# Reordered attention step: the third score unit issued before the value product, and the denominator transpose moved one place later in the order of probability-transpose fills

A Trainium2 kernel in raw Bass, reviewed for correctness before it was run.

## The reference

~~~python
import numpy as np
import jax
import jax.numpy as jnp
def _softmax(x, axis=-1):
    return jax.nn.softmax(x, axis=axis)
def _gelu(x):
    return jax.nn.gelu(x, approximate=True)
def _silu(x):
    return jax.nn.silu(x)
def _sigmoid(x):
    return jax.nn.sigmoid(x)
def _layernorm(x, axis=-1, eps=1e-05):
    m = jnp.mean(x, axis=axis, keepdims=True)
    v = jnp.var(x, axis=axis, keepdims=True)
    return (x - m) / jnp.sqrt(v + eps)
def _scatter_add(tgt, idx, src, axis=0):
    return tgt.at[idx].add(src)
def _segment_sum(src, seg, n):
    return jax.ops.segment_sum(src, seg, n)
kernel_name = 'mk_prb_d1_jaxref_r4_65530d'
def setup_inputs(seed: int=0):
    np.random.seed(seed)
    _w = jnp.asarray
    def _L0_attn_setup():
        import jax, jax.numpy as jnp
        import numpy as np
        B, S, D_MODEL, N_HEADS = (2, 512, 512, 16)
        HEAD_DIM = D_MODEL // N_HEADS
        ROPE_BASE = 10000.0
        def _rope_cos_sin(seq_len, head_dim, dtype):
            inv_freq = 1.0 / ROPE_BASE ** (jnp.arange(0, head_dim, 2, dtype=jnp.float32) / head_dim)
            t = jnp.arange(seq_len, dtype=jnp.float32)
            freqs = jnp.outer(t, inv_freq)
            emb = jnp.concatenate([freqs, freqs], axis=-1)
            return (jnp.cos(emb).astype(dtype), jnp.sin(emb).astype(dtype))
        def _rotate_half(x):
            half = x.shape[-1] // 2
            return jnp.concatenate([-x[..., half:], x[..., :half]], axis=-1)
        def _apply_rope(q, k):
            cos, sin = _rope_cos_sin(q.shape[2], q.shape[3], q.dtype)
            cos = cos[None, None]
            sin = sin[None, None]
            q = q * cos + _rotate_half(q) * sin
            k = k * cos + _rotate_half(k) * sin
            return (q, k)
        key = jax.random.key(seed)
        kx, kq, kk, kv, ko = jax.random.split(key, 5)
        s = 1.0 / np.sqrt(D_MODEL)
        return {'x': jax.random.normal(kx, (B, S, D_MODEL), dtype=jnp.float32), 'Wq': jax.random.normal(kq, (D_MODEL, D_MODEL), dtype=jnp.float32) * s, 'Wk': jax.random.normal(kk, (D_MODEL, D_MODEL), dtype=jnp.float32) * s, 'Wv': jax.random.normal(kv, (D_MODEL, D_MODEL), dtype=jnp.float32) * s, 'Wo': jax.random.normal(ko, (D_MODEL, D_MODEL), dtype=jnp.float32) * s}
    _L0_attn_in = _L0_attn_setup()
    def _L0_ffn_setup():
        import jax, jax.numpy as jnp
        import numpy as np
        NUM_EXPERTS_PER_TOK = 2
        key = jax.random.key(seed)
        k1, k2, k3, k4 = jax.random.split(key, 4)
        B, S, D, O, E = (4, 512, 512, 512, 8)
        x = jax.random.normal(k1, (B, S, D), dtype=jnp.float32)
        gate_w = jax.random.normal(k2, (E, D), dtype=jnp.float32) * (1.0 / np.sqrt(D))
        expert_w = jax.random.normal(k3, (E, O, D), dtype=jnp.float32) * (1.0 / np.sqrt(D))
        expert_b = jax.random.normal(k4, (E, O), dtype=jnp.float32) * 0.01
        return {'x': x, 'gate_w': gate_w, 'expert_w': expert_w, 'expert_b': expert_b}
    _L0_ffn_in = _L0_ffn_setup()
    _d = {'L0_attn_x': _L0_attn_in['x'], 'L0_attn_Wq': _L0_attn_in['Wq'], 'L0_attn_Wk': _L0_attn_in['Wk'], 'L0_attn_Wv': _L0_attn_in['Wv'], 'L0_attn_Wo': _L0_attn_in['Wo'], 'L0_ffn_gate_w': _L0_ffn_in['gate_w'], 'L0_ffn_expert_w': _L0_ffn_in['expert_w'], 'L0_ffn_expert_b': _L0_ffn_in['expert_b']}
    _x0 = _d['L0_attn_x']
    _d['L0_attn_x'] = jax.random.normal(jax.random.fold_in(jax.random.key(seed), 1), (8, 512, 512), dtype=_x0.dtype)
    del _x0
    return _d
def reference(L0_attn_x, L0_attn_Wq, L0_attn_Wk, L0_attn_Wv, L0_attn_Wo, L0_ffn_gate_w, L0_ffn_expert_w, L0_ffn_expert_b):
    def _L0_attn_ref(x, Wq, Wk, Wv, Wo):
        import jax, jax.numpy as jnp
        import numpy as np
        B, S, D_MODEL, N_HEADS = (2, 512, 512, 16)
        HEAD_DIM = D_MODEL // N_HEADS
        ROPE_BASE = 10000.0
        def _rope_cos_sin(seq_len, head_dim, dtype):
            inv_freq = 1.0 / ROPE_BASE ** (jnp.arange(0, head_dim, 2, dtype=jnp.float32) / head_dim)
            t = jnp.arange(seq_len, dtype=jnp.float32)
            freqs = jnp.outer(t, inv_freq)
            emb = jnp.concatenate([freqs, freqs], axis=-1)
            return (jnp.cos(emb).astype(dtype), jnp.sin(emb).astype(dtype))
        def _rotate_half(x):
            half = x.shape[-1] // 2
            return jnp.concatenate([-x[..., half:], x[..., :half]], axis=-1)
        def _apply_rope(q, k):
            cos, sin = _rope_cos_sin(q.shape[2], q.shape[3], q.dtype)
            cos = cos[None, None]
            sin = sin[None, None]
            q = q * cos + _rotate_half(q) * sin
            k = k * cos + _rotate_half(k) * sin
            return (q, k)
        bsz, seq_len, _ = x.shape
        def proj(W):
            return (x @ W.T).reshape(bsz, seq_len, N_HEADS, HEAD_DIM).transpose(0, 2, 1, 3)
        q, k, v = (proj(Wq), proj(Wk), proj(Wv))
        q, k = _apply_rope(q, k)
        scores = jnp.einsum('bhqd,bhkd->bhqk', q, k) / jnp.sqrt(jnp.float32(HEAD_DIM)).astype(x.dtype)
        causal = jnp.tril(jnp.ones((seq_len, seq_len), dtype=bool))
        scores = jnp.where(causal[None, None], scores, jnp.finfo(scores.dtype).min)
        attn = jax.nn.softmax(scores, axis=-1)
        out = jnp.einsum('bhqk,bhkd->bhqd', attn, v)
        out = out.transpose(0, 2, 1, 3).reshape(bsz, seq_len, D_MODEL)
        return out @ Wo.T
    def _L0_ffn_ref(x, gate_w, expert_w, expert_b):
        import jax, jax.numpy as jnp
        import numpy as np
        NUM_EXPERTS_PER_TOK = 2
        B, S, D = x.shape
        xf = x.reshape(B * S, D)
        gate_logits = xf @ gate_w.T
        top_vals, top_idx = jax.lax.top_k(gate_logits, NUM_EXPERTS_PER_TOK)
        w = jax.nn.softmax(top_vals.astype(jnp.float32), axis=-1).astype(x.dtype)
        y_all = jnp.einsum('td,eod->teo', xf, expert_w) + expert_b[None, :, :]
        y_sel = jnp.take_along_axis(y_all, top_idx[:, :, None], axis=1)
        out = jnp.sum(y_sel * w[:, :, None], axis=1)
        return out.reshape(B, S, -1)
    x = L0_attn_x
    xn = _layernorm(x, axis=-1)
    x = x + _L0_attn_ref(xn, L0_attn_Wq, L0_attn_Wk, L0_attn_Wv, L0_attn_Wo) + _L0_ffn_ref(xn, L0_ffn_gate_w, L0_ffn_expert_w, L0_ffn_expert_b)
    return x
_drawn_inputs = setup_inputs
def setup_inputs(seed=0):
    import zlib
    import numpy as np
    out = dict(_drawn_inputs(seed))
    spreads = {}
    factors = {'L0_ffn_expert_b': 8.0}
    for name, (base, spread) in spreads.items():
        noise = np.random.default_rng([zlib.crc32(name.encode()), seed]).standard_normal(out[name].shape)
        drawn = base * np.exp(spread * noise) if base else spread * noise
        out[name] = jnp.asarray(drawn.astype(out[name].dtype))
    for name, factor in factors.items():
        out[name] = (out[name] * factor).astype(out[name].dtype)
    return out
~~~

## The kernel before

This version passed the check below.

Parts that the change does not touch are left out, as marked.

~~~python
import numpy as np
import concourse.bass as bass
from concourse import mybir
F32 = mybir.dt.float32
F16 = mybir.dt.float16
BF16 = mybir.dt.bfloat16
I32 = mybir.dt.int32
ALU = mybir.AluOpType
ACT = mybir.ActivationFunctionType
AX = mybir.AxisListType
P = 128
EXP_ONE = 1 << 23
EPS = 1e-5
LOG_X = 11
LOG_W = 14
LOG_V = 20
MASKED = -3.0e38
class Steps:
    def __init__(self, engine, sem):
        self.engine, self.sem, self.n, self.before = engine, sem, 0, 0
    def link(self, ins, wait=None):
        self.n += 1
# ... lines 23 to 31 left out
def moe_attention_layer(nc, x, w_all, gate, bias, trig, small, out):
    B, S, D = x.shape
    NM = w_all.shape[0]
    E = gate.shape[2]
    NQ = NM - E
    C = D // P
    J = S // P
    T = B * S
    NT = T // P
    NTILE = -(-(2 * NT + E - 1) // 4) * 4
    NCOL = E * NT + 8
    HG = 4
    G = D // P
    HD = P // HG
    N = B * G
# ... lines 47 to 49 left out
    xn_rows = nc.dram_tensor("xn_rows", (T, 2 * D), F16, kind="Internal").ap()
    slot_table = nc.dram_tensor("slot_table", (P * NCOL, 1), I32, kind="Internal").ap()
    qk_rows = nc.dram_tensor("qk_rows", (2, 2, P, 2, S), F16, kind="Internal").ap()
    y_rows = nc.dram_tensor("y_rows", (NTILE * P, D), F32, kind="Internal").ap()
# ... lines 54 to 157 left out
    psum = nc.alloc_psum_tensor("psum", [P, 8, 512], F32)
    banks = [psum[:, i, :] for i in range(8)]
    def s_banks(u):
        return psum[:, BANK_S + 2 * u:BANK_S + 2 * u + 2, :]
    def half(bank):
        return banks[bank].bitcast(F16)
    def sem(name):
        return nc.alloc_semaphore(name)
# ... lines 166 to 186 left out
    v_summed, v_read, factors_done = sem("v_summed"), sem("v_read"), sem("factors_done")
    scores_done, shift_done, exp_done, pt_turned = (sem(n) for n in ("scores_done", "shift_done", "exp_done", "pt_turned"))
    pt_copied = [sem(f"pt_copied{u}") for u in range(2)]
    rden_done, pv_done, o_read, o_hi, o_lo = (sem(n) for n in ("rden_done", "pv_done", "o_read", "o_hi", "o_lo"))
    wo_done, wo_read, sum_done = (sem(n) for n in ("wo_done", "wo_read", "sum_done"))
# ... lines 192 to 195 left out
    BANK_XT, BANK_GATE, BANK_RANK = 0, 4, 6
    def scale_ops(dve, own, m, at=None):
        own.link(dve.tensor_scalar(expo[:, m].bitcast(F32), amax_all[:, m if at is None else at], 2.0 ** -60, None, ALU.max))
        own.link(dve.tensor_scalar(expo[:, m], expo[:, m], 0x7F800000, None, ALU.bitwise_and))
        own.link(dve.tensor_scalar(up[:, m], expo[:, m], -1.0, float((254 + LOG_W) * EXP_ONE), ALU.mult, ALU.add))
        return dve.tensor_scalar(down[:, m], expo[:, m], float(-(LOG_W + LOG_X) * EXP_ONE), None, ALU.add)
    def wait_apart(engine, on, value):
        engine.wait_ge(on, value)
        engine.sem_inc(waited_apart, 1)
    def fresh(engine, value):
        r = engine.alloc_register()
        engine.reg_mov(r, value)
        return engine.snap(r, min_val=1, max_val=B - 2)
    GM = NM
    BANK_S, BANK_PT, BANK_MISC = 0, 4, 6
    BANK_Q, BANK_O = BANK_MISC, BANK_MISC + 1
    UNITS = 2 * J
    PT_FILLS = 13
    FILL_R = 2
    def fill(n, a):
        return PT_FILLS * n + a - 3
    def fills(k):
        return {7: (0, 1), 0: (3,), 1: (4,), 2: (5,), 3: (6,), 4: (7, 8), 5: (9, 10), 6: (11, 12)}[k]
    BY_ACT = (1, FILL_R, 6, 8, 10, 12)
    def pt_bank(g, a):
        return (PT_FILLS * g + a - 3) % 2
    def fills_up_to(bank, b, g, a):
        return b * (G * PT_FILLS // 2) + (PT_FILLS * g + a - 3 - bank) // 2 + 1
    def two_on(b, g):
        if g + 2 < G:
            return b, g + 2
        return None if isinstance(b, int) and b == B - 1 else (b + 1, g + 2 - G)
    def part(k, a):
        i, pair = k // 2, k % 2
        n = i + 1
        if len(fills(k)) == 1:
            return ([(2 * pair + h, j, (h * n + j) * P) for h in range(2) for j in range(n)],
                    lambda bank: bank[:, 0:2 * n * P].rearrange("p (h j t) -> p h j t", h=2, j=n),
                    pT[:, 2 * pair:2 * pair + 2, 0:n, i * P:(i + 1) * P])
        h = 2 * pair + fills(k).index(a)
        return ([(h, j, j * P) for j in range(n)],
                lambda bank: bank[:, 0:n * P].rearrange("p (j t) -> p j t", j=n),
                pT[:, h, 0:n, i * P:(i + 1) * P])
    block = nc.Block()
    with block:
        @block.sync
        def _(sp):
            sp.dma_start(small_sb[:], small).then_inc(const_in, 16)
            sp.dma_start(gate_f[:], gate).then_inc(gate_in, 16)
            def load(b, u, first=False):
                if not first:
                    sp.wait_ge(xn_done, b - 1)
                sp.dma_start(x_in[u][:], x_v[bass.ds(b, 1)].rearrange("b p j d -> p (b j) d")).then_inc(x_loaded[u], 16)
                if not first:
                    sp.wait_ge(w_lo_done, b)
                sp.dma_start(w_in[u][:], w_all[bass.ds(b, 1)].rearrange("b p c d -> p (b c) d")).then_inc(w_loaded[u], 16)
# ... lines 252 to 290 left out
            sp.wait_ge(y_done, NTILE)
            def store_qk(what, b, g, first=False):
                n, u = G * b + g, g % 2
                wait_apart(sp, qk_lo, 2 * n + what + 1)
                if not first:
                    wait_apart(sp, (q_stacked, k_stacked)[what][u], 16 * 4 * (b * (G // 2) + g // 2))
                sp.dma_start(qk_rows[u, what], qk_hl[what][:]).then_inc(qk_stored[what], 16)
            def stack(what, b, g, first=False):
                stacks, done, order = ((q_stack, q_stacked, (0, 1, 0, 1)), (k_stack, k_stacked, (0, 0, 1, 1)))[what]
                n, u = G * b + g, g % 2
                wait_apart(sp, qk_stored[what], 16 * (n + 1))
                if not first:
                    wait_apart(sp, scores_done, UNITS * (n - 1))
                for place_no, half_no in enumerate(order):
# ... lines 305 to 343 left out
        def _(pool):
# ... lines 345 to 358 left out
            for u in range(2):
                last = pool.iota(token_no[u][:], [[P, J]], base=u * S, channel_multiplier=1)
                own.link(last) if u == 0 else last.then_inc(consts_made, 1)
            pool.wait_ge(amax_done, 1)
            pool.partition_all_reduce(amax_all[:, GM:GM + 1], amax[:, GM:GM + 1], P, bass.bass_isa.ReduceOp.max)\
# ... lines 364 to 397 left out
            pool.wait_ge(w_lo_done, NM + 1)
            def gather(s, u, turn, first=False):
                col = pool.value_load(exp_col[0:1, 1, bass.ds(s, 1)], min_val=0, max_val=NCOL - 1)
                if not first:
# ... lines 402 to 422 left out
            def low_o(n, u, g):
                pool.wait_ge(o_hi, n + 1)
                pool.tensor_tensor(o_hl[u][:, g, 1, :], o_sb[:], o_hl[u][:, g, 0, :], ALU.subtract).then_inc(o_lo, 1)
            def gather_y(w, u, first=False):
                if not first:
                    pool.wait_ge(sum_done, w - 1)
                own.link(pool.tensor_copy(idx_y[u][:], slots[:, :, bass.ds(w, 1)].rearrange("p k w -> p (k w)")), wait_apart)
                for k in range(2):
                    pool.indirect_dma_start(y_in[u][:, k, :], None, y_rows, bass.IndirectOffsetOnAxis(ap=idx_y[u][:, k:k + 1], axis=0))\
                        .then_inc(y_back[u], 16)
            def attention_step(b, u, g, prev=True, sums=True):
                n, ahead = G * b + g, two_on(b, g)
                if ahead:
# ... lines 436 to 452 left out
            for g in range(G):
                attention_step(0, 0, g, prev=g > 0, sums=False)
            for w in range(2):
                gather_y(w, w, True)
# ... lines 457 to 469 left out
        def _(act):
            act.wait_ge(scale_done, 1)
            act.activation(gate_hl[:, :, 0:E], gate_f[:], ACT.Identity, scale=up[:, GM:GM + 1].bitcast(F32)).then_inc(w_hi_done, 1)
            def batch(b, u, half_b, first=False):
                act.wait_ge(var_done, b + 1)
                act.activation(std[:], var_eps[:], ACT.Sqrt).then_inc(std_done, 1)
                act.wait_ge(xn_done, b + 1)
                if not first:
                    act.wait_ge(xn_stored[u], 16 * half_b)
                    act.wait_ge(xt_done, J * (b - 1))
# ... lines 480 to 495 left out
            for m in range(E, NM):
                act.wait_ge(scale_done, m + 2)
                act.activation(w_att[:, m - E, 0, :, :], wq_in[m % 2][:], ACT.Identity,
                               scale=up[:, m:m + 1].bitcast(F32)).then_inc(w_hi_done, 1)
            def copy_xgT(s, u, first=False):
                act.wait_ge(xg_turned, s + 1)
                if not first:
                    act.wait_ge(y_done, s - 1)
                act.activation(x_gT[u][:], half(u).rearrange("p (c t) -> p c t", t=P), ACT.Copy).then_inc(xgT_copied, 1)
# ... lines 505 to 507 left out
            with act.Fori(1, NTILE // 2) as i:
                for u in range(2):
                    copy_xgT(2 * i + u, u)
            def high_qk(what, n, first=False):
                act.wait_ge(qk_roped, 2 * n + what + 1)
                if not first:
                    act.wait_ge(qk_stored[what], 16 * n)
                act.activation(qk_hl[what][:, 0, :], plain[what][:], ACT.Copy).then_inc(qk_hi, 1)
            def take_v(n, g, prev):
                act.wait_ge(v_summed, n + 1)
                if prev:
                    act.wait_ge(pv_done, n - 1)
                act.activation(v_sb[g % 2][:], banks[BANK_O][:].rearrange("p (j d) -> p j d", j=J), ACT.Copy,
                               scale=2.0 ** -LOG_V).then_inc(v_read, 1)
            def exps(b, g, k, free=True):
                n, i, pair = G * b + g, k // 2, k % 2
                W = (i + 1) * P
                act.wait_ge(shift_done, UNITS * n + k + 1)
                if free:
                    act.wait_ge(pt_turned, (fill(n, fills(k - 2)[-1]) if k >= 2 else fill(n, fills(7)[-1]) if k == 1
                                            else fill(n - 1, fills(6)[-1])) + 1)
                for h in range(2):
                    last = act.activation(p_sb[k % 2][:, h, 0:W], banks[BANK_S + 2 * (k % 2) + h][:, 0:W], ACT.Exp,
                                          bias=shift[:, k % 2, h:h + 1], scale=factors[:, 0:1],
                                          accum_out=den[g % 2][:, i, 2 * pair + h:2 * pair + h + 1])
                last.then_inc(exp_done, 1)
            def copy_pt(b, g, k, a):
                n = G * b + g
                bank = pt_bank(g, a)
                act.wait_ge(pt_turned, fill(n, a) + 1)
                _, view, to = part(k, a)
                act.activation(to, view(banks[BANK_PT + bank]), ACT.Copy).then_inc(pt_copied[bank], 1)
            def high_o(n, u, g):
                act.activation(o_hl[u][:, g, 0, :], o_sb[:], ACT.Copy).then_inc(o_hi, 1)
            def attention_step(b, u, g, prev=True, nxt=True):
                n = G * b + g
                exps(b, g, 0, prev)
                if prev:
                    copy_pt(b, g, 7, 1)
                exps(b, g, 1, prev)
                if prev:
                    bank = pt_bank(g, FILL_R)
                    act.wait_ge(pt_turned, fill(n, FILL_R) + 1)
                    if not (isinstance(n, int) and n == 1):
                        act.wait_ge(o_lo, n - 1)
                    act.activation(o_sb[:], banks[BANK_PT + bank][:], ACT.Copy).then_inc(pt_copied[bank], 1)
                exps(b, g, 2)
                if prev:
                    act.wait_ge(o_read, n)
                    if g == 1 and not (isinstance(b, int) and b < 2):
                        act.wait_ge(wo_done, J * (b - 1))
                    high_o(n - 1, u if g else 1 - u, (g - 1) % G)
                exps(b, g, 3)
                if two_on(b, g):
                    high_qk(0, n + 2)
                exps(b, g, 4)
                if prev:
                    act.wait_ge(pv_done, n)
                copy_pt(b, g, 3, 6)
                exps(b, g, 5)
                if two_on(b, g):
                    high_qk(1, n + 2)
                copy_pt(b, g, 4, 8)
                exps(b, g, 6)
                copy_pt(b, g, 5, 10)
                exps(b, g, 7)
                copy_pt(b, g, 6, 12)
                if nxt:
                    take_v(n + 1, g + 1, prev)
            act.wait_ge(y_scaled, NTILE)
            for n in range(2):
                for what in range(2):
                    high_qk(what, n, n == 0)
            take_v(0, 0, False)
            act.wait_ge(factors_done, 1)
            for g in range(G):
                attention_step(0, 0, g, prev=g > 0)
            with act.Fori(0, B // 2 - 1) as i:
                for u in range(2):
                    for g in range(G):
                        attention_step(2 * i + 1 + u, 1 - u, g)
            for g in range(G):
                attention_step(B - 1, 1, g, nxt=g < G - 1)
            copy_pt(B, 0, 7, 1)
            bank = pt_bank(0, FILL_R)
            act.wait_ge(pt_turned, fill(N, FILL_R) + 1)
            act.wait_ge(o_lo, N - 1)
            act.activation(o_sb[:], banks[BANK_PT + bank][:], ACT.Copy).then_inc(pt_copied[bank], 1)
            act.wait_ge(o_read, N)
            high_o(N - 1, 1, G - 1)
        @block.tensor
        def _(pe):
            pe.wait_ge(consts_made, 1)
            def ranks(b, v, first=False):
                bank = banks[BANK_RANK + v]
                pe.wait_ge(chosen_done, b + 1)
                if not first:
                    pe.wait_ge(rank_read, b - 1)
                for j in range(J + 1):
                    o = bank[:, j * E:(j + 1) * E]
                    for k in range(j + (j < J)):
                        now = pe.matmul(o, before16[:] if k == j else ones16[:], chosen[:, k * E:(k + 1) * E],
                                        start=k == 0, stop=k == min(j, J - 1))
                now.then_inc(rank_done, 1)
            def turn_x(b, u, first=False):
                pe.wait_ge(x_lo_done, b + 1)
                for j in range(J):
                    if not first:
                        pe.wait_ge(xT_copied, J * (b - 1) + j + 1)
                    for c in range(2 * C):
                        now = pe.transpose(half(BANK_XT + j)[:, c * P:(c + 1) * P],
                                           x_hl[u][:, j, c // C, c % C * P:(c % C + 1) * P], ident16[:])
                    now.then_inc(xt_done, 1)
            def gate_logits(b, v, first=False):
                bank = banks[BANK_GATE + v]
                pe.wait_ge(xT_copied, J * (b + 1))
                if not first:
                    pe.wait_ge(logit_read, b - 1)
                for j in range(J):
                    toks = bass.ds(b * S + j * P, P)
                    o = bank[:, j * 2 * E:(j + 1) * 2 * E]
                    pe.matmul(o, xT[:, 0, toks], gate_hl[:, 0, :], start=True, stop=False)
                    for c in range(C):
                        pe.matmul(o[:, 0:E], xT[:, C + c, toks], gate_hl[:, c, 0:E], start=False, stop=False)
                    for c in range(1, C):
                        now = pe.matmul(o, xT[:, c, toks], gate_hl[:, c, :], start=False, stop=c == C - 1)
                now.then_inc(gate_done, 1)
            turn_x(0, 0, True)
# ... lines 636 to 651 left out
            ranks(B - 1, 1)
            def turn_xg(s, u4, u2, turn, first=False):
                pe.wait_ge(gathered[u4], 16 * (turn + 1))
                if not first:
                    pe.wait_ge(xgT_copied, s - 1)
                for c in range(2 * C):
                    now = pe.transpose(half(u2)[:, c * P:(c + 1) * P], x_g[u4][:, c * P:(c + 1) * P], ident16[:])
                now.then_inc(xg_turned, 1)
            def expert(s, u, first=False):
                e = pe.value_load(exp_col[0:1, 0, bass.ds(s, 1)], min_val=0, max_val=E - 1)
                pe.wait_ge(xgT_copied, s + 1)
                if not first:
                    pe.wait_ge(y_scaled, s - 1)
                n = 0
# ... lines 666 to 685 left out
                expert(s, s % 2)
            def scores(b, g, k, free=True):
                n, i, pair = G * b + g, k // 2, k % 2
                W = (i + 1) * P
                if free:
                    pe.wait_ge(exp_done, UNITS * n + k - 1)
                for h in range(2):
                    o, head = banks[BANK_S + 2 * (k % 2) + h], 2 * pair + h
                    pe.matmul(o[:, 0:W], q_stack[g % 2][:, head, i * P:(i + 1) * P], k_stack[g % 2][:, head, 0:W],
                              start=True, stop=False)
                    last = pe.matmul(o[:, W - P:W], ident16[:], causal[:], start=False, stop=True)
                last.then_inc(scores_done, 1)
            def turn_p(b, g, k):
                n = G * b + g
                pe.wait_ge(exp_done, UNITS * (n - 1 if k == 7 else n) + k + 1)
                for a in fills(k):
                    bank = pt_bank(g, a)
                    wait = fills_up_to(bank, b, g, a) - 1
                    if not isinstance(wait, int) or wait > 0:
                        pe.wait_ge(pt_copied[bank], wait)
                    blocks, _, _ = part(k, a)
                    for head, j, col in blocks:
                        last = pe.transpose(banks[BANK_PT + bank][:, col:col + P], p_sb[k % 2][:, head % 2, j * P:(j + 1) * P], ident32[:])
                    last.then_inc(pt_turned, 1)
            def times_v(b, g, nxt=True):
                n = G * b + g
                for bank in range(2):
                    pe.wait_ge(pt_copied[bank], fills_up_to(bank, b, g, 1))
                pe.wait_ge(v_read, n + 1 if nxt else n)
                for j in range(J):
                    for h in range(HG):
                        last = pe.matmul(banks[BANK_O][h * HD:(h + 1) * HD, j * P:S], v_sb[(g - 1) % 2][:, j, h * HD:(h + 1) * HD],
                                         pT[:, h, j, j * P:S], start=j == 0, stop=j == J - 1)
                last.then_inc(pv_done, 1)
                bank = pt_bank(g, FILL_R)
                pe.wait_ge(rden_done, n)
                pe.wait_ge(pt_copied[bank], fills_up_to(bank, b, g, FILL_R) - 1)
                for i in range(J):
                    last = pe.transpose(banks[BANK_PT + bank][:, i * P:(i + 1) * P],
                                        rden_wide[:, i].rearrange("p h d -> p (h d)"), ident32[:])
                last.then_inc(pt_turned, 1)
            PASSES = ((0, 0), (0, 1), (1, 0))
            def project_qk(what, b, g, free):
                pieces = []
                for c in range(C):
                    for m, (xp, wp) in enumerate(PASSES):
                        def piece(c=c, m=m, xp=xp, wp=wp):
                            if c == 0 and m == 0 and free:
                                for s_, v_ in free:
                                    pe.wait_ge(s_, v_)
                            now = pe.matmul(banks[BANK_Q][:], w_att[:, what, wp, c, g * P:(g + 1) * P],
                                            xT[:, xp * C + c, bass.ds(b * S, S)],
                                            start=c == 0 and m == 0, stop=c == C - 1 and m == 2)
                            if c == C - 1 and m == 2:
                                now.then_inc(qk_summed, 1)
                        pieces.append(piece)
                return pieces
            def project_v(b, g, free):
                pieces = []
                for j in range(J):
                    for m, (xp, wp) in enumerate(PASSES):
                        def piece(j=j, m=m, xp=xp, wp=wp):
                            if j == 0 and m == 0 and free:
                                for s_, v_ in free:
                                    pe.wait_ge(s_, v_)
                            for c in range(C):
                                now = pe.matmul(banks[BANK_O][:, j * P:(j + 1) * P], xT[:, xp * C + c, bass.ds(b * S + j * P, P)],
                                                w_att[:, 2, wp, c, g * P:(g + 1) * P],
                                                start=m == 0 and c == 0, stop=m == 2 and c == C - 1)
                            if j == J - 1 and m == 2:
                                now.then_inc(v_summed, 1)
                        pieces.append(piece)
                return pieces
            def project_out(b, u, j, bank, free):
                pieces = []
                for c in range(C):
                    for m, (xp, wp) in enumerate(PASSES):
                        def piece(c=c, m=m, xp=xp, wp=wp):
                            if c == 0 and m == 0:
                                pe.wait_ge(o_lo, G * (b + 1))
                                for s_, v_ in free:
                                    pe.wait_ge(s_, v_)
                            now = pe.matmul(banks[bank][:], o_hl[u][:, c, xp, j * P:(j + 1) * P], w_att[:, 3, wp, c, :],
                                            start=c == 0 and m == 0, stop=c == C - 1 and m == 2)
                            if c == C - 1 and m == 2:
                                now.then_inc(wo_done, 1)
                        pieces.append(piece)
                return pieces
            def attention_step(b, u, g, prev=True, nxt=True, sums=True):
                n = G * b + g
                ahead, qk, wo, vs = two_on(b, g), [], [], []
                if ahead:
                    qk = project_qk(0, *ahead, [(qk_rotated, 2 * n + 4)]) + project_qk(1, *ahead, [(qk_rotated, 2 * n + 5)])
                if nxt:
                    vs = project_v(*((b, g + 1) if g + 1 < G else (b + 1, 0)), [(wo_read, J * (b - 1) + g + 1)] if sums else [(o_read, n)] if prev else [(v_read, 1)])
                if sums:
                    wo = project_out(b - 1, 1 - u, g, BANK_O, [(o_read, n)])
                fillers = [qk[:6], [], qk[6:12], qk[12:18], qk[18:24], wo, vs[:4], vs[4:]]
                for done in (q_stacked, k_stacked):
                    pe.wait_ge(done[g % 2], 16 * 4 * (b * (G // 2) + g // 2 + 1))
                for k in range(UNITS):
                    scores(b, g, k, not (isinstance(n, int) and n == 0 and k < 2))
                    if k == 1 and prev:
                        times_v(b, g)
                    for piece in fillers[k]:
                        piece()
                    if k > 0:
                        turn_p(b, g, k - 1)
                    elif prev:
                        turn_p(b, g, 7)
            pe.wait_ge(xgT_copied, NTILE)
            pe.wait_ge(w_lo_done, NM + 1)
            for g in range(2):
                for what in range(2):
                    for piece in project_qk(what, 0, g, [(qk_rotated, 2 * g + what)] if g + what else []):
                        piece()
            for piece in project_v(0, 0, []):
                piece()
            pe.wait_ge(y_scaled, NTILE)
            for g in range(G):
                attention_step(0, 0, g, prev=g > 0, sums=False)
            with pe.Fori(0, B // 2 - 1) as i:
                for u in range(2):
                    for g in range(G):
                        attention_step(fresh(pe, 2 * i + 1 + u), 1 - u, g)
            for g in range(G):
                attention_step(B - 1, 1, g, nxt=g < G - 1)
            turn_p(B, 0, 7)
            times_v(B, 0, nxt=False)
            for j in range(J):
                for piece in project_out(B - 1, 1, j, BANK_O if j % 2 == 0 else BANK_Q,
                                         [(o_read, N), (qk_rotated, 2 * N)] if j < 2 else [(wo_read, J * (B - 1) + j - 1)]):
                    piece()
        @block.vector
        def _(dve):
# ... lines 821 to 829 left out
            dve.scalar_tensor_tensor(gate_hl[:, :, E:2 * E], gate_f[:], up[:, GM:GM + 1].bitcast(F32), gate_hl[:, :, 0:E],
                                     ALU.mult, ALU.subtract).then_inc(w_lo_done, 1)
            def normalise(b, u, half_b, first=False):
                dve.wait_ge(x_loaded[u], 16 * (half_b + 1))
                for j in range(J):
# ... lines 835 to 847 left out
                own.link(dve.scalar_tensor_tensor(rstd[:], r0[:], float(2 ** LOG_X), r1[:], ALU.mult, ALU.mult))
                if not first:
                    dve.wait_ge(x_hi_done, b)
                    dve.wait_ge(x_lo_done, b)
# ... lines 852 to 863 left out
            def over_e(ap):
                return ap.unsqueeze(2).broadcast_to([P, J, E])
            def route(b, u, half_b, first=False):
                dve.wait_ge(gate_done, b + 1)
                dve.tensor_reduce(out=logit[:], in_=banks[BANK_GATE + u][:, 0:2 * E * J].rearrange("p (j h e) -> p j e h", h=2, e=E),
                                  axis=AX.X, op=ALU.add).then_inc(logit_read, 1)
                dve.wait_ge(logit_read, b + 1)
                for k, of in enumerate((logit, rest)):
# ... lines 872 to 876 left out
                    if k == 0:
                        own.link(dve.scalar_tensor_tensor(rest[:], one_hot[0][:], MASKED, logit[:], ALU.mult, ALU.add))
                if not first:
                    dve.wait_ge(rank_done, b)
                dve.tensor_tensor(chosen[:].rearrange("p (j e) -> p j e", j=J), one_hot[0][:], one_hot[1][:], ALU.add)\
# ... lines 882 to 898 left out
            LINKS = 2 + 5 + 3 + 11 + 1 + 2 + 1 + 3
# ... lines 900 to 960 left out
            for m in range(E, NM):
                dve.wait_ge(amax_everywhere, m + 2)
                scale_ops(dve, own, bass.ds(m, 1)).then_inc(scale_done, 1)
                if m + 1 < NM and m == E:
                    largest(m + 1)
                dve.wait_ge(w_hi_done, m + 2)
                dve.scalar_tensor_tensor(w_att[:, m - E, 1, :, :], wq_in[m % 2][:], up[:, m:m + 1].bitcast(F32),
                                         w_att[:, m - E, 0, :, :], ALU.mult, ALU.subtract).then_inc(w_lo_done, 1)
                if m + 2 < NM and m >= E:
                    largest(m + 2)
            dve.wait_ge(bias_loaded, 16)
            dve.wait_ge(w_lo_done, NM + 1)
            def scale_y(s, u, turn, first=False):
                e = dve.value_load(exp_col[0:1, 0, bass.ds(s, 1)], min_val=0, max_val=E - 1)
                dve.wait_ge(y_done, s + 1)
                if not first:
                    dve.wait_ge(y_stored[u], 16 * turn)
                dve.scalar_tensor_tensor(y_sb[u][:], banks[4 + u % 2][:], down[:, bass.ds(e, 1)].bitcast(F32),
# ... lines 979 to 995 left out
            swap = [(i + HD // 2) % HD for i in range(HD)]
            def rotate(what, n, first=False):
                w = 2 * n + what
                wait_apart(dve, qk_summed, w + 1)
                if not first:
                    wait_apart(dve, qk_lo, w - 1)
                dve.stream_shuffle(turned[what][:], banks[BANK_Q][:], swap)
                dve.tensor_tensor(plain[what][:], banks[BANK_Q][:], trig_sb[:, 0, :], ALU.mult).then_inc(qk_rotated, 1)
            def shifts(b, g, k):
                n, i = G * b + g, k // 2
                W = (i + 1) * P
                dve.wait_ge(scores_done, UNITS * n + k + 1)
                own.link(dve.tensor_reduce(out=top[:, k % 2, :], in_=s_banks(k % 2)[:, :, 0:W], axis=AX.X, op=ALU.max))
                dve.tensor_scalar(shift[:, k % 2, :], top[:, k % 2, :], factors[:, 1:2], None, ALU.mult).then_inc(shift_done, 1)
            def copy_pt(b, g, k, a):
                bank = pt_bank(g, a)
                dve.wait_ge(pt_turned, fill(G * b + g, a) + 1)
                _, view, to = part(k, a)
                dve.tensor_copy(to, view(banks[BANK_PT + bank])).then_inc(pt_copied[bank], 1)
            def reciprocals(n, g):
                dve.wait_ge(exp_done, UNITS * n)
                own.link(dve.reciprocal(rden[:, :, :, 0], den[(g - 1) % 2][:]))
                dve.tensor_copy(rden_wide[:], rden[:].broadcast_to([P, J, HG, HD])).then_inc(rden_done, 1)
            def normalise_o(b, g):
                n, bank = G * b + g, pt_bank(g, FILL_R)
                dve.wait_ge(pv_done, n)
                dve.wait_ge(pt_copied[bank], fills_up_to(bank, b, g, FILL_R))
                dve.tensor_tensor(o_sb[:], banks[BANK_O][:], o_sb[:], ALU.mult).then_inc(o_read, 1)
            def add_up(b, j, bank):
                u, w = j % 2, J * b + j
                dve.wait_ge(wo_done, w + 1)
                dve.wait_ge(x_again[u], 16 * (b * (J // 2) + j // 2 + 1))
                dve.scalar_tensor_tensor(sum_sb[u][:], banks[bank], factors[:, 2:3], sum_sb[u][:], ALU.mult, ALU.add)\
                    .then_inc(wo_read, 1)
                dve.wait_ge(wo_read, w + 1)
                dve.wait_ge(y_back[u], 32 * (b * (J // 2) + j // 2 + 1))
                own.link(dve.scalar_tensor_tensor(sum_sb[u][:], y_in[u][:, 0, :], w12[:, 0, bass.ds(w, 1)], sum_sb[u][:], ALU.mult, ALU.add))
                dve.scalar_tensor_tensor(sum_sb[u][:], y_in[u][:, 1, :], w12[:, 1, bass.ds(w, 1)], sum_sb[u][:], ALU.mult, ALU.add)\
                    .then_inc(sum_done, 1)
            def attention_step(b, g, prev=True, sums=True):
                n = G * b + g
                if prev:
                    reciprocals(n, g)
                shifts(b, g, 0)
                if prev:
                    copy_pt(b, g, 7, 0)
                shifts(b, g, 1)
                if prev:
                    dve.wait_ge(pv_done, n)
                copy_pt(b, g, 0, 3)
                shifts(b, g, 2)
                if prev:
                    normalise_o(b, g)
                if two_on(b, g):
                    rotate(0, n + 2)
                copy_pt(b, g, 1, 4)
                shifts(b, g, 3)
                copy_pt(b, g, 2, 5)
                for k, a in ((4, None), (5, 7), (6, 9), (7, 11)):
                    shifts(b, g, k)
                    if k == 4 and two_on(b, g):
                        rotate(1, n + 2)
                    if a:
                        copy_pt(b, g, k - 1, a)
                    if k == 5 and sums:
                        add_up(b - 1, g, BANK_O)
            for n in range(2):
                for what in range(2):
                    rotate(what, n, n == 0)
            for g in range(G):
                attention_step(0, g, prev=g > 0, sums=False)
            own.enter(2 * (G * (UNITS + 1) + J))
            with dve.Fori(0, B // 2 - 1) as i:
# ... lines 1069 to 1075 left out
            reciprocals(N, 0)
            copy_pt(B, 0, 7, 0)
            normalise_o(B, 0)
            for j in range(J):
                add_up(B - 1, j, BANK_O if j % 2 == 0 else BANK_Q)
def kernel(**inputs):
    from concourse import bacc
# ... lines 1083 to 1085 left out
    B, S, D = x.shape
    E = a["L0_ffn_gate_w"].shape[0]
    J, C, T = S // P, D // P, B * S
    NTILE = -(-(2 * (T // P) + E - 1) // 4) * 4
    def chunks(w):
        return w.T.reshape(C, P, w.shape[0]).transpose(1, 0, 2)
    mats = [a["L0_ffn_expert_w"][e] for e in range(E)] + [a["L0_attn_" + n] for n in ("Wq", "Wk", "Wv", "Wo")]
    HEAD = D // 16
# ... lines 1094 to 1098 left out
    trig = np.stack([np.tile(np.cos(emb) * down, (4, 1)), np.tile(np.sin(emb) * sign * down, (4, 1))], axis=1).astype(np.float32)
    small = np.concatenate([np.tile(E - np.arange(E), J), np.arange(E) * T, np.arange(NTILE)]).astype(np.float32)
    arrays = {
# ... lines 1102 to 1106 left out
        "small": np.tile(small, (P, 1)),
    }
    nc = bacc.Bacc("TRN2", target_bir_lowering=False, num_devices=1)
    args = [nc.dram_tensor(n, v.shape, mybir.dt.from_np(v.dtype), kind="ExternalInput").ap() for n, v in arrays.items()]
    out = nc.dram_tensor("out", x.shape, F32, kind="ExternalOutput").ap()
    moe_attention_layer(nc, *args, out)
    r = run_bass_kernel_spmd(nc, [arrays], core_ids=[0])
    return r.results[0]["out"]
~~~

## The change

The attention step should keep ScalarE and VectorE supplied while TensorE runs the previous head group's value product. The scores of unit 2 and the transpose of unit 0 are therefore issued before `times_v`, the shift of unit 2 moves ahead of the `pv_done` wait and the copy of unit 0, and the exponentials of unit 2 move ahead of the denominator copy. The denominator transpose becomes fill 3 and the transpose of unit 0 becomes fill 2. The first step, which has no denominator fill, and the tail, which has no unit 0, keep their old numbers through `is_first` and `fill_r`.

~~~diff
--- before.py
+++ after.py
@@ -210,14 +210,19 @@
     BANK_S, BANK_PT, BANK_MISC = 0, 4, 6
     BANK_Q, BANK_O = BANK_MISC, BANK_MISC + 1
     UNITS = 2 * J
     PT_FILLS = 13
-    FILL_R = 2
+    FILL_R = 3
     def fill(n, a):
         return PT_FILLS * n + a - 3
-    def fills(k):
-        return {7: (0, 1), 0: (3,), 1: (4,), 2: (5,), 3: (6,), 4: (7, 8), 5: (9, 10), 6: (11, 12)}[k]
-    BY_ACT = (1, FILL_R, 6, 8, 10, 12)
+    def fills(k, first=False):
+        if first and k == 0:
+            return (FILL_R,)
+        return {7: (0, 1), 0: (2,), 1: (4,), 2: (5,), 3: (6,), 4: (7, 8), 5: (9, 10), 6: (11, 12)}[k]
+    def fill_r(b):
+        return 2 if isinstance(b, int) and b == B else FILL_R
+    def is_first(b, g):
+        return g == 0 and isinstance(b, int) and b == 0
     def pt_bank(g, a):
         return (PT_FILLS * g + a - 3) % 2
     def fills_up_to(bank, b, g, a):
         return b * (G * PT_FILLS // 2) + (PT_FILLS * g + a - 3 - bank) // 2 + 1
@@ -523,9 +528,9 @@
                 n, i, pair = G * b + g, k // 2, k % 2
                 W = (i + 1) * P
                 act.wait_ge(shift_done, UNITS * n + k + 1)
                 if free:
-                    act.wait_ge(pt_turned, (fill(n, fills(k - 2)[-1]) if k >= 2 else fill(n, fills(7)[-1]) if k == 1
+                    act.wait_ge(pt_turned, (fill(n, fills(k - 2, is_first(b, g))[-1]) if k >= 2 else fill(n, fills(7)[-1]) if k == 1
                                             else fill(n - 1, fills(6)[-1])) + 1)
                 for h in range(2):
                     last = act.activation(p_sb[k % 2][:, h, 0:W], banks[BANK_S + 2 * (k % 2) + h][:, 0:W], ACT.Exp,
                                           bias=shift[:, k % 2, h:h + 1], scale=factors[:, 0:1],
@@ -544,16 +549,15 @@
                 exps(b, g, 0, prev)
                 if prev:
                     copy_pt(b, g, 7, 1)
                 exps(b, g, 1, prev)
+                exps(b, g, 2)
                 if prev:
-                    bank = pt_bank(g, FILL_R)
-                    act.wait_ge(pt_turned, fill(n, FILL_R) + 1)
+                    bank = pt_bank(g, fill_r(b))
+                    act.wait_ge(pt_turned, fill(n, fill_r(b)) + 1)
                     if not (isinstance(n, int) and n == 1):
                         act.wait_ge(o_lo, n - 1)
                     act.activation(o_sb[:], banks[BANK_PT + bank][:], ACT.Copy).then_inc(pt_copied[bank], 1)
-                exps(b, g, 2)
-                if prev:
                     act.wait_ge(o_read, n)
                     if g == 1 and not (isinstance(b, int) and b < 2):
                         act.wait_ge(wo_done, J * (b - 1))
                     high_o(n - 1, u if g else 1 - u, (g - 1) % G)
@@ -588,10 +592,10 @@
                         attention_step(2 * i + 1 + u, 1 - u, g)
             for g in range(G):
                 attention_step(B - 1, 1, g, nxt=g < G - 1)
             copy_pt(B, 0, 7, 1)
-            bank = pt_bank(0, FILL_R)
-            act.wait_ge(pt_turned, fill(N, FILL_R) + 1)
+            bank = pt_bank(0, fill_r(B))
+            act.wait_ge(pt_turned, fill(N, fill_r(B)) + 1)
             act.wait_ge(o_lo, N - 1)
             act.activation(o_sb[:], banks[BANK_PT + bank][:], ACT.Copy).then_inc(pt_copied[bank], 1)
             act.wait_ge(o_read, N)
             high_o(N - 1, 1, G - 1)
@@ -697,9 +701,9 @@
                 last.then_inc(scores_done, 1)
             def turn_p(b, g, k):
                 n = G * b + g
                 pe.wait_ge(exp_done, UNITS * (n - 1 if k == 7 else n) + k + 1)
-                for a in fills(k):
+                for a in fills(k, is_first(b, g)):
                     bank = pt_bank(g, a)
                     wait = fills_up_to(bank, b, g, a) - 1
                     if not isinstance(wait, int) or wait > 0:
                         pe.wait_ge(pt_copied[bank], wait)
@@ -716,11 +720,11 @@
                     for h in range(HG):
                         last = pe.matmul(banks[BANK_O][h * HD:(h + 1) * HD, j * P:S], v_sb[(g - 1) % 2][:, j, h * HD:(h + 1) * HD],
                                          pT[:, h, j, j * P:S], start=j == 0, stop=j == J - 1)
                 last.then_inc(pv_done, 1)
-                bank = pt_bank(g, FILL_R)
+                bank = pt_bank(g, fill_r(b))
                 pe.wait_ge(rden_done, n)
-                pe.wait_ge(pt_copied[bank], fills_up_to(bank, b, g, FILL_R) - 1)
+                pe.wait_ge(pt_copied[bank], fills_up_to(bank, b, g, fill_r(b)) - 1)
                 for i in range(J):
                     last = pe.transpose(banks[BANK_PT + bank][:, i * P:(i + 1) * P],
                                         rden_wide[:, i].rearrange("p h d -> p (h d)"), ident32[:])
                 last.then_inc(pt_turned, 1)
@@ -783,17 +787,20 @@
                 fillers = [qk[:6], [], qk[6:12], qk[12:18], qk[18:24], wo, vs[:4], vs[4:]]
                 for done in (q_stacked, k_stacked):
                     pe.wait_ge(done[g % 2], 16 * 4 * (b * (G // 2) + g // 2 + 1))
                 for k in range(UNITS):
-                    scores(b, g, k, not (isinstance(n, int) and n == 0 and k < 2))
-                    if k == 1 and prev:
-                        times_v(b, g)
+                    if k != 2:
+                        scores(b, g, k, not (isinstance(n, int) and n == 0 and k < 2))
                     for piece in fillers[k]:
                         piece()
                     if k > 0:
                         turn_p(b, g, k - 1)
                     elif prev:
                         turn_p(b, g, 7)
+                    if k == 1:
+                        scores(b, g, 2)
+                        if prev:
+                            times_v(b, g)
             pe.wait_ge(xgT_copied, NTILE)
             pe.wait_ge(w_lo_done, NM + 1)
             for g in range(2):
                 for what in range(2):
@@ -1016,11 +1023,11 @@
                 dve.wait_ge(exp_done, UNITS * n)
                 own.link(dve.reciprocal(rden[:, :, :, 0], den[(g - 1) % 2][:]))
                 dve.tensor_copy(rden_wide[:], rden[:].broadcast_to([P, J, HG, HD])).then_inc(rden_done, 1)
             def normalise_o(b, g):
-                n, bank = G * b + g, pt_bank(g, FILL_R)
+                n, bank = G * b + g, pt_bank(g, fill_r(b))
                 dve.wait_ge(pv_done, n)
-                dve.wait_ge(pt_copied[bank], fills_up_to(bank, b, g, FILL_R))
+                dve.wait_ge(pt_copied[bank], fills_up_to(bank, b, g, fill_r(b)))
                 dve.tensor_tensor(o_sb[:], banks[BANK_O][:], o_sb[:], ALU.mult).then_inc(o_read, 1)
             def add_up(b, j, bank):
                 u, w = j % 2, J * b + j
                 dve.wait_ge(wo_done, w + 1)
@@ -1039,12 +1046,12 @@
                 shifts(b, g, 0)
                 if prev:
                     copy_pt(b, g, 7, 0)
                 shifts(b, g, 1)
+                shifts(b, g, 2)
                 if prev:
                     dve.wait_ge(pv_done, n)
-                copy_pt(b, g, 0, 3)
-                shifts(b, g, 2)
+                copy_pt(b, g, 0, fills(0, is_first(b, g))[0])
                 if prev:
                     normalise_o(b, g)
                 if two_on(b, g):
                     rotate(0, n + 2)
~~~

## The check

The check is the build for the chip, then a run in the instruction-level simulator with its race detector on. The run must end, and the outputs must be finite and agree with the reference within bounds. The ways it can end:

A. it passes
B. a data race: two accesses to the same memory (SBUF, PSUM or DRAM) that nothing orders, a PSUM bank conflict among them
C. a semaphore race: a wait that different increments can meet, or an increment or clear that is not ordered with a wait and can change what the wait sees
D. deadlock or hang: instructions wait on each other for ever, whether the build finds the cycle, the simulator stops, or the run times out
E. NaN or inf turns up in an output or on the way
F. wrong values: finite, but they differ from the reference by more than the check allows
G. a read of memory that was never written or still holds another tile's data, or an access out of bounds
H. the build refuses the kernel: no space, an operand or instruction that the hardware rules do not allow, or a check of the builder such as low-precision accumulation
I. the chip stops the program with an error

## The review, before the run

Sizes: J=4, G=4, UNITS=8, N=32, and 13 fills per step. Fill f of step n is 13n+a-3, and its bank is the parity of f.

**Fill numbering against PE order.** A regular step issues `turn_p(7)` (a=0,1), `turn_p(0)` (a=2), `scores(2)`, `times_v` (a=3), then `turn_p(1)` (a=4) and so on. This matches the new `fills` table.
- In step 0 there is no a=0,1 or denominator fill. `fills(0, True)` gives a=3, so f=0. PE, the ACT wait for unit 2 and the DVE copy all pass `is_first(b, g)`. Loop values of `b` are not ints, so they take a=2.
- In the tail, `turn_p(B,0,7)` gives f=413 and 414. `fill_r(B)=2` gives f=415. ACT waits for `fill(N,2)+1`=416, the exact total of increments.

**`pt_copied[bank]`, incremented by ACT and DVE.** Each fill waits until the previous fill on its bank has been copied.
- a=2 waits for a=0 (DVE). The denominator a=3 waits for a=1 (ACT). a=4 waits for a=2, and a=5 waits for a=3.
- In the tail, a=2 on bank 1 waits for 208+(-1)+1-1=207, which is the number of odd fills up to 413.
- At most one copy per bank is outstanding, so the increments from the two engines are ordered.
- The `times_v` wait `fills_up_to(bank, b, g, 1)` cannot be met by the copy of a=2, because that copy waits for `pv_done`.

**`pT`, the doubtful place.** The transpose of unit 0 now precedes the value product that reads the old `pT`. The transpose only writes a PSUM bank. The overwrite of `pT` is the DVE `copy_pt(b, g, 0, ...)`, and `dve.wait_ge(pv_done, n)` still stands directly before it. ACT's first new write to `pT`, `copy_pt(b, g, 3, 6)`, keeps its own `pv_done` wait.

**`p_sb[0]`.** `exps(2)` overwrites what `turn_p(0)` reads. It waits for `fill(n,2)+1`=13n, or 1 in step 0, which is the count after that transpose. `exps(1)` and `exps(0)` keep their waits.

**Score banks and `shift`.** `scores(2)` still waits for `exp_done` at 8n+1, so banks 0 and 1 and `shift[:,0]` are free of `exps(0)`. `shifts(2)` waits for `scores_done` at 8n+3. The score order stays 0, 1, 2, 3 with no repeat, since `k != 2` skips the old place.

**`o_sb`, `rden_wide` and `BANK_O`.**
- The ACT denominator copy waits for `o_lo` at n-1, and `normalise_o` waits for that copy through the renumbered count. `high_o` follows `o_read`.
- `rden_wide` is rewritten after eight more exponentials. Units 3 to 7 follow the copy on ACT, so the transposes have finished.
- `BANK_O` waits (`v_read`, `o_read`, `wo_read`) are unchanged.

**Deadlock.**
- DVE `shifts(2)` needs PE `scores(2)`. That needs `exps(0)` and, through `turn_p(0)`, the DVE `copy_pt(7,0)`. Both come earlier.
- `times_v` needs a=0,1 copied, `v_read` and `rden_done`. None depends on `exps(2)`.
- ACT `exps(2)` needs `shifts(2)`, which needs `scores(2)`, and a=2; `scores(2)` and a=2 are both issued before `times_v`.
- DVE then waits for `pv_done`, copies a=2, and waits for the ACT denominator copy, which follows `exps(2)`.
- PE at k=2 finishes the Q projection before `turn_p(1)`, and `rotate(0)` follows `normalise_o`. No cycle appears.
- In step 0 the first fills need no copy wait, since `wait` is 0.
- `high_o` against `high_qk`, and `normalise_o` against `rotate`, keep their order. The Pool code that is not shown sees the same order of events.

**Counts, build and numerics.** The `own.link` calls per step do not change, so `own.enter(2 * (G * (UNITS + 1) + J))` holds. `part` ignores `a` for a single-fill unit, so a=2 and a=3 give the same view. `BY_ACT` is removed, and no shown code uses it. Apart from the PSUM banks of the swapped a=2 and a=3, operands and arithmetic are the same.

Least trust goes to the renumbered a=2/a=3 pair in the first and last steps. The numbers above close both.

A 91%, B 3%, C 2%, D 2%, E 0%, F 1%, G 0%, H 1%, I 0%.

Forecast: A.

## The result

The version passed the check.

## An earlier try

An earlier version of this change deadlocked:

~~~text
DeadlockException: Deadlock detected!
simulate(): machine quiescent with 8 timeline(s) still parked — deadlock:
  core 0 I-11143: parked on SemWait { wait: SyncWait { sync_type: semaphore, id: 175, ant_name: Some("o_lo"), wait_mode: sem_ge_imm, wait_value: Some(32), wait_reg: None }, receive_overhead_ns: 12 }
  core 0 I-14107: parked on SemWait { wait: SyncWait { sync_type: semaphore, id: 169, ant_name: Some("pt_copied0"), wait_mode: sem_ge_imm, wait_value: Some(209), wait_reg: None }, receive_overhead_ns: 7 }
  core 0 I-14109: parked on DeviceAcquire { device: Engine { engine: DVE, component: WAIT_STAGE }, role: OTHER, parts: DeviceParts { mask: 65535, mode: 0 } }
  core 0 I-1968: parked on SemWait { wait: SyncWait { sync_type: semaphore, id: 174, ant_name: Some("o_hi"), wait_mode: sem_ge_imm, wait_value: Some(32), wait_reg: None }, receive_overhead_ns: 35 }
  core 0 I-1970: parked on DeviceAcquire { device: Engine { engine: Pool, component: WAIT_STAGE }, role: OTHER, parts: DeviceParts { mask: 65535, mode: 0 } }
  core 0 I-1972: parked on DeviceAcquire { device: Engine { engine: Pool, component: WAIT_STAGE }, role: OTHER, parts: DeviceParts { mask: 65535, mode: 0 } }
[cut]
~~~

From that version to this one:

~~~diff
--- before.py
+++ after.py
@@ -212,18 +212,20 @@
     UNITS = 2 * J
     PT_FILLS = 13
     FILL_R = 3
     def fill(n, a):
         return PT_FILLS * n + a - 3
     def fills(k, first=False):
         if first and k == 0:
             return (FILL_R,)
         return {7: (0, 1), 0: (2,), 1: (4,), 2: (5,), 3: (6,), 4: (7, 8), 5: (9, 10), 6: (11, 12)}[k]
+    def fill_r(b):
+        return 2 if isinstance(b, int) and b == B else FILL_R
     def is_first(b, g):
         return g == 0 and isinstance(b, int) and b == 0
     def pt_bank(g, a):
         return (PT_FILLS * g + a - 3) % 2
     def fills_up_to(bank, b, g, a):
         return b * (G * PT_FILLS // 2) + (PT_FILLS * g + a - 3 - bank) // 2 + 1
     def two_on(b, g):
         if g + 2 < G:
             return b, g + 2
@@ -544,20 +546,20 @@
                 act.activation(o_hl[u][:, g, 0, :], o_sb[:], ACT.Copy).then_inc(o_hi, 1)
             def attention_step(b, u, g, prev=True, nxt=True):
                 n = G * b + g
                 exps(b, g, 0, prev)
                 if prev:
                     copy_pt(b, g, 7, 1)
                 exps(b, g, 1, prev)
                 exps(b, g, 2)
                 if prev:
-                    bank = pt_bank(g, FILL_R)
-                    act.wait_ge(pt_turned, fill(n, FILL_R) + 1)
+                    bank = pt_bank(g, fill_r(b))
+                    act.wait_ge(pt_turned, fill(n, fill_r(b)) + 1)
                     if not (isinstance(n, int) and n == 1):
                         act.wait_ge(o_lo, n - 1)
                     act.activation(o_sb[:], banks[BANK_PT + bank][:], ACT.Copy).then_inc(pt_copied[bank], 1)
                     act.wait_ge(o_read, n)
                     if g == 1 and not (isinstance(b, int) and b < 2):
                         act.wait_ge(wo_done, J * (b - 1))
                     high_o(n - 1, u if g else 1 - u, (g - 1) % G)
                 exps(b, g, 3)
                 if two_on(b, g):
@@ -585,20 +587,20 @@
             for g in range(G):
                 attention_step(0, 0, g, prev=g > 0)
             with act.Fori(0, B // 2 - 1) as i:
                 for u in range(2):
                     for g in range(G):
                         attention_step(2 * i + 1 + u, 1 - u, g)
             for g in range(G):
                 attention_step(B - 1, 1, g, nxt=g < G - 1)
             copy_pt(B, 0, 7, 1)
-            bank = pt_bank(0, FILL_R)
-            act.wait_ge(pt_turned, fill(N, FILL_R) + 1)
+            bank = pt_bank(0, fill_r(B))
+            act.wait_ge(pt_turned, fill(N, fill_r(B)) + 1)
             act.wait_ge(o_lo, N - 1)
             act.activation(o_sb[:], banks[BANK_PT + bank][:], ACT.Copy).then_inc(pt_copied[bank], 1)
             act.wait_ge(o_read, N)
             high_o(N - 1, 1, G - 1)
         @block.tensor
         def _(pe):
             pe.wait_ge(consts_made, 1)
             def ranks(b, v, first=False):
                 bank = banks[BANK_RANK + v]
@@ -713,21 +715,21 @@
                 n = G * b + g
                 for bank in range(2):
                     pe.wait_ge(pt_copied[bank], fills_up_to(bank, b, g, 1))
                 pe.wait_ge(v_read, n + 1 if nxt else n)
                 for j in range(J):
                     for h in range(HG):
                         last = pe.matmul(banks[BANK_O][h * HD:(h + 1) * HD, j * P:S], v_sb[(g - 1) % 2][:, j, h * HD:(h + 1) * HD],
                                          pT[:, h, j, j * P:S], start=j == 0, stop=j == J - 1)
                 last.then_inc(pv_done, 1)
-                bank = pt_bank(g, FILL_R)
+                bank = pt_bank(g, fill_r(b))
                 pe.wait_ge(rden_done, n)
-                pe.wait_ge(pt_copied[bank], fills_up_to(bank, b, g, FILL_R) - 1)
+                pe.wait_ge(pt_copied[bank], fills_up_to(bank, b, g, fill_r(b)) - 1)
                 for i in range(J):
                     last = pe.transpose(banks[BANK_PT + bank][:, i * P:(i + 1) * P],
                                         rden_wide[:, i].rearrange("p h d -> p (h d)"), ident32[:])
                 last.then_inc(pt_turned, 1)
             PASSES = ((0, 0), (0, 1), (1, 0))
             def project_qk(what, b, g, free):
                 pieces = []
                 for c in range(C):
                     for m, (xp, wp) in enumerate(PASSES):
@@ -1016,21 +1018,21 @@
                 bank = pt_bank(g, a)
                 dve.wait_ge(pt_turned, fill(G * b + g, a) + 1)
                 _, view, to = part(k, a)
                 dve.tensor_copy(to, view(banks[BANK_PT + bank])).then_inc(pt_copied[bank], 1)
             def reciprocals(n, g):
                 dve.wait_ge(exp_done, UNITS * n)
                 own.link(dve.reciprocal(rden[:, :, :, 0], den[(g - 1) % 2][:]))
                 dve.tensor_copy(rden_wide[:], rden[:].broadcast_to([P, J, HG, HD])).then_inc(rden_done, 1)
             def normalise_o(b, g):
-                n, bank = G * b + g, pt_bank(g, FILL_R)
+                n, bank = G * b + g, pt_bank(g, fill_r(b))
                 dve.wait_ge(pv_done, n)
-                dve.wait_ge(pt_copied[bank], fills_up_to(bank, b, g, FILL_R))
+                dve.wait_ge(pt_copied[bank], fills_up_to(bank, b, g, fill_r(b)))
                 dve.tensor_tensor(o_sb[:], banks[BANK_O][:], o_sb[:], ALU.mult).then_inc(o_read, 1)
             def add_up(b, j, bank):
                 u, w = j % 2, J * b + j
                 dve.wait_ge(wo_done, w + 1)
                 dve.wait_ge(x_again[u], 16 * (b * (J // 2) + j // 2 + 1))
                 dve.scalar_tensor_tensor(sum_sb[u][:], banks[bank], factors[:, 2:3], sum_sb[u][:], ALU.mult, ALU.add)\
                     .then_inc(wo_read, 1)
                 dve.wait_ge(wo_read, w + 1)
                 dve.wait_ge(y_back[u], 32 * (b * (J // 2) + j // 2 + 1))
~~~

## Which parts matter

Each of these was run through the same check:

- the change without its part at lines 527 to 550 (from `act.wait_ge(pt_turned, (fill(n, fills(k - 2)[-1]) if k >= 2 else fill(`) of the kernel before: deadlocked ("DeadlockException: Deadlock detected! / simulate(): machine quiescent with 26 timeline(s) still parked — deadlock: /   core 0 I-12301: parked on SemWait { wait: SyncWait { sync_type: semaphore, id: 167, ant_name: Some("exp_done"), wait_mode: sem_ge_imm, wait_value: Some(8), wait_reg: None }, receive_overhead_ns: 7 }")
- the change without its part at lines 554 to 593 (from `exps(b, g, 2)`) of the kernel before: failed with a data race ("RaceCondition: Single-core race (core 0) / WRITE(p_sb0_149) without proper synchronization with prior op WRITE(p_sb0_149) which is Activation instruction #144, but this WRITE is only synchronized with Activation instructions through #141. / Prior Instruction I-2217 : ACT Activation wait:S[pt_turned]>=1 out=[dt.float32@p_sb0_149_set:[[1024, 128], [1, 256]], dt.float32@den0_160_set+4:[[16, 128], [1, 1]]] in=[dt.float32@psum_set:[[4096, 128], [1, 256]], dt.float32@shift_159_set:[[4, 128], [1, 1]], dt.float32@factors_63_set:[[3, 128], [1, 1]], 0] func=Activa")
- the change without its part at lines 701 to 722 (from `for a in fills(k):`) of the kernel before: produced NaN or inf ("NonfiniteError: o_hl0_134 has 8192 nonfinite elements, 12.5%")

## Why

The change swaps two neighbouring fills and moves unit 2 ahead of `times_v`. It holds because every engine uses one numbering, including in the first step and the tail, where the numbering is irregular.

**Tail.** Step 0 issues ten fills (a=3 to 12), the next 31 steps issue 13 each, and the tail issues two probability fills and one denominator fill. `pt_turned` therefore ends at 10+403+3 = 416.
- With `fill_r(B)` equal to 2, ACT waits for `fill(N, fill_r(B)) + 1` = 416.
- The earlier try kept `FILL_R` = 3 there, so ACT waited for 417.

In that try PE's `times_v` passes its own wait: `pt_copied[0]` needs 208, and the even fills up to 414 give 208. PE raises `pt_turned` to 416 and then stops in `project_out` on `o_lo` at 32. ACT's wait stands before its denominator copy and before `high_o(N - 1, 1, G - 1)`.
- DVE's `normalise_o` waits for that copy, printed as `pt_copied0` at 209.
- Pool waits for `o_hi` at 32, which `high_o` would give, and PE waits for Pool.

ACT's own wait is not among the printed lines; the count supplies it.

**First step.** PE must call the only fill of unit 0 a=3, on bank 0, as DVE's `fills(0, is_first(b, g))[0]` does. The run without the part at lines 701 to 722 restores `fills(k)` in `turn_p` (and `FILL_R` in `times_v`, which differs only in the tail).
- PE then writes a=2 into bank 1, while DVE copies bank 0 into `pT` for heads 0 and 1 of token tile 0.
- The reported 8192 elements equal 64 partitions times 128 tokens, and 12.5% of one 128×512 write of `high_o`. The match is inferred. How the stale contents become nonfinite is not shown.

**`p_sb[0]`.** `exps(b, g, 2)` overwrites what `turn_p(0)` reads, and waits for that transpose through `fills(k - 2, is_first(b, g))`. Without `is_first`, step 0 would wait for `fill(0, 2) + 1` = 0, which by itself orders nothing; `shifts(2)` and `scores(2)`, which PE issues after `turn_p(0)`, would still stand between (that slip alone: not run).

**Exactly one unit 2 per step.** Two runs show the count matters.
- Without lines 527 to 550, the new `exps(b, g, 2)` is absent and the old one is still removed. Step 0 gives seven increments of `exp_done`, and the printed wait for 8 is never met.
- Without lines 554 to 593, unit 2 is exponentiated twice. The printed prior write waits for `pt_turned` at 1 and writes 256 columns of `p_sb0`, which is unit 2 of step 0. Nothing orders the repeat against it.

**`pT`.** Unit 0 is now transposed before the value product reads the old `pT`, but only into PSUM. The overwrite is DVE's `copy_pt`, and `dve.wait_ge(pv_done, n)` stands directly before it. Moving the copy above that wait would race with the matmuls (not run).

**Score banks.** `scores(b, g, 2)` waits for `exp_done` at 8n+1, so `exps(0)` has left banks 0 and 1 and `shift[:, 0]`.

The part-left-out runs each remove several lines. They do not isolate the `is_first` wait in `exps` or the moves on DVE, and nothing shown measures a gain in time.

## On a chip

The Trainium skill's PSUM page says that two engines touching one bank and quadrant at once raise an error, and that colliding reads return wrong data. The orderings by `pt_turned`, `pt_copied`, `scores_done` and `exp_done` satisfied the simulator's race detector, but no chip run is shown. Whether the new order saves time on a chip rests on nothing shown.

## The review in hindsight

The forecast was right. The deciding step was counting the irregular ends rather than only a regular step: the tail wait was worked out as 416, "the exact total of increments", and the first step was checked on PE, ACT and DVE together. The review named "the renumbered a=2/a=3 pair in the first and last steps" as the least trusted place. The earlier try failed in the tail, and the run without the PE part failed in a way that fits the first.

The claim that "the score order stays 0, 1, 2, 3 with no repeat" was made for PE. The same check on ACT, that `exps(b, g, 2)` occurs once per step, was not written down, and two of the runs show that it carries weight. The order on ACT is used in the deadlock section and is correct, so this is a gap in the writing and not an error.

## What to carry to other kernels

When work in a pipelined loop is renumbered, count the semaphore's final total through the first step and the tail, and compare it with the largest wait; a regular step can be correct while the tail waits for one increment too many. Check that the producer and every consumer choose the same number, and hence the same bank, in those irregular steps. When an instruction is moved, confirm on each engine that it now occurs exactly once: one missing left a wait unmet, and one repeated raced with itself on the same engine.
